# A change to a kernel

A Trainium2 kernel in raw Bass. Each change is traced through the code before it is run; then its result is given, and at the end why.

## The inputs

From the reference program:

~~~python
kernel_name = 'mk_gps_d2_gnn_r32_e562d3'
~~~

The reference program's inputs, by name, type and shape:

~~~text
x: float32 [625, 256]
src: int32 [20000]
dst: int32 [20000]
L0_gnn_W_l: float32 [256, 256]
L0_gnn_W_r: float32 [256, 256]
L0_gnn_att: float32 [4, 64]
L0_gnn_bias: float32 [256]
L0_gnn_gamma: float32 [256]
L0_gnn_beta: float32 [256]
L0_mix_ln1_g: float32 [256]
L0_mix_ln1_b: float32 [256]
L0_mix_Wx: float32 [256, 256]
L0_mix_bx: float32 [256]
L0_mix_Wq: float32 [32, 4]
L0_mix_Wk: float32 [32, 4]
L0_mix_Wv: float32 [32, 32]
L0_mix_Wo: float32 [256, 256]
L0_mix_bo: float32 [256]
L0_mix_ln2_g: float32 [256]
L0_mix_ln2_b: float32 [256]
L0_mix_W1: float32 [256, 1024]
L0_mix_b1: float32 [1024]
L0_mix_W2: float32 [1024, 256]
L0_mix_b2: float32 [256]
L0_ffn_gate_w: float32 [256, 16]
L0_ffn_gate_b: float32 [16]
L0_ffn_w1: float32 [16, 256, 512]
L0_ffn_w2: float32 [16, 256, 512]
L0_ffn_w3: float32 [16, 512, 256]
L1_gnn_Wq: float32 [256, 256]
L1_gnn_bq: float32 [256]
L1_gnn_Wk: float32 [256, 256]
L1_gnn_bk: float32 [256]
L1_gnn_Wv: float32 [256, 256]
L1_gnn_bv: float32 [256]
L1_gnn_Wskip: float32 [256, 256]
L1_gnn_bskip: float32 [256]
L1_gnn_Wgate: float32 [1, 768]
L1_gnn_bgate: float32 [1]
L1_gnn_ln_w: float32 [256]
L1_gnn_ln_b: float32 [256]
L1_gnn_prelu_a: float32 []
L1_mix_kln_weight: float32 [8, 1, 32]
L1_mix_kln_bias: float32 [8, 1, 32]
L1_mix_vln_weight: float32 [8, 1, 32]
L1_mix_vln_bias: float32 [8, 1, 32]
L1_ffn_ln1_w: float32 [256]
L1_ffn_ln2_w: float32 [256]
L1_ffn_wq: float32 [256, 256]
L1_ffn_wk: float32 [128, 256]
L1_ffn_wv: float32 [128, 256]
L1_ffn_wo: float32 [256, 256]
L1_ffn_router_w: float32 [8, 256]
L1_ffn_w1: float32 [8, 682, 256]
L1_ffn_w2: float32 [8, 256, 682]
L1_ffn_w3: float32 [8, 682, 256]
~~~

## The kernel

This version passes the check below. Parts that the changes do not touch are left out, as marked.

~~~python
from contextlib import ExitStack
import numpy as np
import concourse.bass as bass
from concourse import mybir
ALU = mybir.AluOpType
ACT = mybir.ActivationFunctionType
AX = mybir.AxisListType
F32 = mybir.dt.float32
BF16 = mybir.dt.bfloat16
F32R = mybir.dt.float32r
FP16 = mybir.dt.float16
I32 = mybir.dt.int32
U32 = mybir.dt.uint32
N, D, E = 625, 256, 20000
P, T = 125, 5
K2 = D // 128
CHUNKS = [(0, 375, (0, 1, 2)), (375, 250, (3, 4))]
H = 4
# ... lines 19 to 46 left out
CW = HALF + 1
# ... lines 48 to 52 left out
VECS = [["att", "ln1_g", "ln1_b", "bo", "ln2_g", "ln2_b", "b2", "g_bias", "g_gamma", "g_beta"],
# ... lines 54 to 56 left out
V_GATEB = len(VECS[0]) * D
V_SIZE0 = V_GATEB + NE0
V_BGATE = len(VECS[1]) * D
V_PRELU = V_BGATE + 1
V_SIZE = V_PRELU + 1
# ... lines 62 to 73 left out
SLOTS = 128
# ... lines 75 to 82 left out
UNITS1 = [TILES1[:4], TILES1[4:]]
NBLK1 = (2 * N - NE1) // SLOTS + NE1
# ... lines 85 to 102 left out
    before = 16 * SINGLE * G * (1 - which) + 8 * (j - SINGLE * G + odd * (1 - 2 * which))
    return g * (8 * G) + before
class Chain:
    def __init__(self, eng, sem, base=0):
        self.eng, self.sem, self.base, self.n = eng, sem, base, 0
    def note(self, ins):
        self.n += 1
        return ins.then_inc(self.sem, 1)
    def fence(self):
        self.eng.wait_ge(self.sem, self.base + self.n)
    def link(self, ins):
        self.note(ins)
        self.fence()
ARENA = 18436
def build(nc, x_in, src_in, dst_in, rows_in, vec0_in, vec1_in, fb_in, w0_in, w1_in, w2_in, mixw_in, exp0_in,
          exp0o_in, exp1_in, exp1o_in, exp1r_in, rope_in, out):
    ctx = ExitStack()
    with ctx:
        sems = {}
        def sem(name):
            if name not in sems:
                sems[name] = ctx.enter_context(nc.semaphore(name))
            return sems[name]
        def sb(name, shape, dt=F32):
            return ctx.enter_context(nc.sbuf_tensor(name, shape, dt))
        xl_tab = nc.dram_tensor("xl_tab", [N, D], F32).ap()
        row_tab = [nc.dram_tensor(f"row_tab{i}", [N, D], F32).ap() for i in range(2)]
# ... lines 130 to 132 left out
        vec = sb("vec", [128, V_SIZE])
# ... lines 134 to 137 left out
        ident = sb("ident", [128, 128])
# ... lines 139 to 143 left out
        x, xn, tc = (sb(n, [P, T, D]) for n in ("x", "xn", "tc"))
        tab, tde = sb("tab", [P, 2, T, D]), sb("tde", [P, 2, T, D])
        ta, tb, td, te = tab[:, 0, :, :], tab[:, 1, :, :], tde[:, 0, :, :], tde[:, 1, :, :]
        xlr = sb("xlr", [P, T, 2 * D])
        fmaps = sb("fmaps", [128, 4, K2, N])
        fa, fb_, fc, fd = (fmaps[:, i, :, :] for i in range(4))
        kvbd = sb("kvbd", [NBLK * KR, D])
        ckv = sb("ckv", [128, K2, 128])
        stats, mv, rstd = sb("stats", [P, T, 6]), sb("mv", [P, T, 2]), sb("rstd", [P, T])
# ... lines 153 to 155 left out
        lg, pr = sb("lg", [P, T, NE0]), sb("pr", [P, T, NE0])
        rsum, rinv = sb("rsum", [P, T]), sb("rinv", [P, T])
# ... lines 158 to 162 left out
        nblocks, first, upto = sb("nblocks", [P, NE0]), sb("first", [P, NE0]), sb("upto", [P, NE0])
# ... lines 164 to 168 left out
        before = sb("before", [P, P], BF16)
# ... lines 170 to 175 left out
        node_id = sb("node_id", [P, T, 2], FP16)
        topw = sb("topw", [P, T, 2])
        wstored = sb("wstored", [P, T, 2])
# ... lines 179 to 184 stand in the diff
        tiny = sb("tiny", [P, 1])
        edge_ids = sb("edge_ids", [P, 3, EC], I32)
        srci, dsti, celli = (edge_ids[:, w, :] for w in range(3))
# ... lines 188 to 236 left out
        SDENSE = [(0, 1), (5, 6), (2, 3), (4, 1), (0, 6)]
# ... lines 238 to 279 left out
        banks = [ctx.enter_context(nc.psum_tensor(f"bank{b}", [128, 512], F32)) for b in range(BANKS)]
# ... lines 281 to 289 left out
        def Vt(layer, name, width=D):
            i = VECS[layer].index(name) * D
            return vec[0:P, i:i + width]
        def W(name, k):
            o, c = WOFF[name]
            return wres[:, k, o:o + c]
# ... lines 296 to 298 left out
        def got(eng, name):
            b, n, _ = ticket[name if isinstance(name, tuple) else (name,)]
            eng.wait_ge(full[b], n)
            return banks[b], free[b]
# ... lines 303 to 306 left out
        def read_out(eng, *key):
            last = {}
            for name, (b, _, n) in ticket.items():
                if name[:len(key)] == key:
                    last[b] = max(last.get(b, 0), n)
            assert last, key
            for b, n in last.items():
                eng.wait_ge(free[b], n)
# ... lines 315 to 317 left out
        steps = [(m, h) for m in range(T) for h in range(H)]
# ... lines 319 to 337 left out
        def _(pe):
            def group(name):
                b = ring["at"] % ring["n"]
                ring["at"] += 1
                return bank_for(name, b)
# ... lines 343 to 352 left out
            def to_fm(name, src):
                for k in range(K2):
                    for c, (off, w, tiles) in enumerate(CHUNKS):
                        bank, done = group((name, k, c))
                        for t in tiles:
# ... lines 358 to 363 stand in the diff
                    for k in range(ks):
                        mm = pe.matmul(bank[0:P, 0:width], f[:, k, t * P:(t + 1) * P], rhs(k),
                                       start=(k == 0), stop=(k == ks - 1))
                    mm.then_inc(done, 1)
            def linear_fm(name, f, weights, m_tiles, ks=K2):
                for m in range(m_tiles):
                    for c, (off, w, _) in enumerate(CHUNKS):
                        bank, done = group((name, m, c))
                        for k in range(ks):
                            mm = pe.matmul(bank[:, 0:w], W(weights, k)[:, m * 128:(m + 1) * 128],
                                           f[:, k, off:off + w], start=(k == 0), stop=(k == ks - 1))
                        mm.then_inc(done, 1)
            pe.wait_ge(sem("ident"), 2)
            pe.wait_ge(sem("xn"), T)
# ... lines 378 to 570 left out
            def experts(name, nblk, units, w_in, w_out, n_out):
# ... lines 572 to 602 left out
                def output(b, s):
# ... lines 604 to 606 left out
                    flat = [x for tiles in units for x in tiles]
# ... lines 608 to 620 left out
                def combine(b, s):
                    k = b - (nblk - KEPT[name])
                    pe.wait_ge(sem(name + "_ids"), nblk)
                    pe.wait_ge(sem(name + "_xsT"), nblk)
                    pe.wait_ge(sem(name + "_ycopied"), b + 1)
                    pe.wait_ge(sem("spread"), kept_before(name) + k + 1)
                    for t in range(T):
                        pe.matmul(kept_sum(t), row_hots[:, k, t * P:(t + 1) * P], y_of(k, s), start=(k == 0),
                                  stop=True, skip_group_check=True).then_inc(sem("combined"), 1)
# ... lines 630 to 650 left out
            for c, (off, w, tiles) in enumerate(CHUNKS):
                pe.wait_ge(sem("xn"), T + tiles[-1] + 1)
# ... lines 653 to 671 left out
            pe.wait_ge(sem("xn"), 3 * T)
# ... lines 673 to 688 left out
            attend("l1", l1_scores, lambda t, h: xlr[:, t, h * HD:h * HD + VW], all_tiles)
            pe.wait_ge(sem("cmix"), 1)
            for k in range(K2):
                bank, done = group(("ckv", k))
                for t in range(T):
# ... lines 694 to 711 stand in the diff
            def l2_scores(i, m, h):
                for c, off, w, _ in chunks_upto(m + 1):
                    bank, done = group(("l2", "s", i, c))
                    pe.matmul(bank[0:P, 0:w], fq[:, h % 2, h // 2, m * P:(m + 1) * P], fc[:, 0, off:off + w],
                              start=True, stop=True).then_inc(done, 1)
            attend("l2", l2_scores, lambda t, h: td[:, t, (h // 2) * HD:(h // 2) * HD + VW], causal_tiles)
            read_out(pe, "l2", "agg")
# ... lines 719 to 726 stand in the diff
            experts("e1", NBLK1, UNITS1,
                    lambda s, q, k, m, rows: exw[:, s, (q * 2 + k) * HID1 + m * HT1:(q * 2 + k) * HID1 + m * HT1 + rows],
                    lambda s, m: exo_r[:, s, :] if m == 5 else exo[0:HT1, s, m * D:(m + 1) * D], 2)
        @block.vector
# ... lines 731 to 740 stand in the diff
                for _ in range(3):
                    own.link(v.tensor_tensor(sq, dst, dst, ALU.mult))
                    own.link(v.scalar_tensor_tensor(sq, sq, -0.5, val, ALU.mult, ALU.mult))
                    own.link(v.scalar_tensor_tensor(dst, sq, 1.5, dst, ALU.add, ALU.mult))
            def layernorm(src, dst, eps, done, stats_of=range(T)):
                for t in stats_of:
                    own.note(v.bn_stats(stats[:, t, :], src[:, t, :]))
                own.fence()
                for t in range(T):
                    own.note(v.bn_aggr(mv[:, t, :], stats[:, t, :]))
                own.fence()
                inverse_root(rstd[:, :], mv[:, :, 1], 1.0, eps)
                for t in range(T):
                    v.tensor_scalar(dst[:, t, :], src[:, t, :], mv[:, t, 0:1], rstd[:, t:t + 1], ALU.subtract,
                                    ALU.mult).then_inc(done[0], 1)
                dve.wait_ge(done[0], done[1])
            def affine(dst, layer, g, b, done):
                own.link(v.tensor_tensor(dst[:, :, :], dst[:, :, :], V(layer, g), ALU.mult))
                v.tensor_tensor(dst[:, :, :], dst[:, :, :], V(layer, b), ALU.add).then_inc(done, 1)
# ... lines 760 to 778 stand in the diff
            def row_sums(r):
                return banks[T + r][0:P, 0:len(PIECES[r]) * D]
# ... lines 781 to 793 left out
            def add_rows(g, *pieces):
                s = g % 2
                dve.wait_ge(sem(f"gathered{s}"), (g // 2 + 1) * (G * 16))
                for r in pieces:
# ... lines 798 to 801 left out
                    ins = v.tensor_tensor(piece, piece, row_sums(r), ALU.add)
                    if r < NP - 1:
                        ins.then_inc(sem("z_read"), 1)
# ... lines 805 to 826 left out
            def onehot_columns(g, s, columns):
                for j in columns:
                    at = bass.ds(g * G + j, 1)
                    v.tensor_scalar(oh_dst[s][:, j, :], iota_n[:, :], dstf[:, at], None, ALU.is_equal)
                    ins = v.tensor_scalar(oh_src[s][:, j, :], iota_n[:, 0:CW], srcf[:, at], src_step[:, at],
# ... lines 832 to 909 left out
            layernorm(x, xn, 1e-5, (sem("xn"), T))
# ... lines 911 to 922 left out
            for t in range(T):
                bank, freed = got(dve, ("lr", t))
                v.tensor_copy(xlr[:, t, :], bank[0:P, :]).then_inc(freed, 1)
# ... lines 926 to 930 left out
            v.tensor_tensor(xr_lo, xr, xr_hi.bitcast(F32), ALU.subtract).then_inc(sem("xr_parts"), 1)
            layernorm(xn, ta, 1e-5, (sem("ln"), T))
            dve.wait_ge(sem("vec0_in"), 16)
            affine(ta, 0, "ln1_g", "ln1_b", sem("mixh"))
# ... lines 935 to 961 left out
            v.tensor_tensor(q4, q4, spread(qst), ALU.subtract).then_inc(sem("qshift"), 1)
# ... lines 963 to 983 left out
            for c, (off, w, _) in enumerate(CHUNKS):
                bank, freed = got(dve, ("qkv", 1, c))
                v.tensor_copy(fb_[:, 1, off:off + w], bank[:, 0:w]).then_inc(freed, 1)
            add_rows(2, 1, 2)
            score_rows(2)
            for t in range(T):
                bank, freed = got(dve, ("attn", t))
                v.tensor_tensor(tb[:, t, :], bank[0:P, 0:D], tb[:, t, :], ALU.add).then_inc(freed, 1)
            read_out(dve, "attn")
            layernorm(tb, ta, 1e-5, (sem("ln"), 2 * T))
            dve.wait_ge(sem("vec0b_in"), 16)
            affine(ta, 0, "ln2_g", "ln2_b", sem("h2"))
# ... lines 996 to 1001 left out
            def add_mix(*tiles):
                for t in tiles:
                    bank, freed = got(dve, ("m2", t))
                    v.tensor_tensor(tb[:, t, :], bank[0:P, 0:D], tb[:, t, :], ALU.add).then_inc(freed, 1)
# ... lines 1006 to 1021 left out
            v.tensor_tensor(xl_lo, xl, xl_hi.bitcast(F32), ALU.subtract).then_inc(sem("xl_parts"), 1)
# ... lines 1023 to 1046 left out
            def normalize(name, m, guard, dst):
                cols = slice(m * H, (m + 1) * H)
                dve.wait_ge(sem(name + "_prob"), (m + 1) * H)
# ... lines 1050 to 1053 left out
                dve.wait_ge(sem(name + "_sum"), (m + 1) * H)
# ... lines 1055 to 1078 left out
            def from_banks(name, mask, scale, tiles_of):
                def take(i, m, h):
# ... lines 1081 to 1090 left out
                    else:
                        dve.sem_inc(sem(name + "_max"), 1)
                return take
            def table_maxima(m):
                dve.wait_ge(sem(f"sdense{m}"), 32 * len(PARTS))
                first, second = (sdense[q] for q in SDENSE[m])
                v.tensor_tensor(first, first, second, ALU.max).then_inc(sem("merged"), 1)
# ... lines 1098 to 1104 left out
            def average(m):
# ... lines 1106 to 1108 left out
                v.tensor_scalar(tc[:, m, :], te[:, m, :], 0.0, None, ALU.min).then_inc(sem("elu_min"), 1)
# ... lines 1110 to 1130 left out
            def norm_again(*tiles):
# ... lines 1132 to 1137 left out
                for t in tiles:
                    v.tensor_scalar(xn[:, t, :], x[:, t, :], mv[:, t, 0:1], rstd[:, t:t + 1], ALU.subtract, ALU.mult)\
                        .then_inc(sem("xn"), 1)
# ... lines 1141 to 1158 left out
            read_out(dve, "l0", "agg")
            dve.wait_ge(sem("xn"), 2 * T)
            def route(name, gate_name, ne, nblk, bias, eps):
# ... lines 1162 to 1168 stand in the diff
                    read_out(dve, gate_name, t)
                    own.link(v.max(top8[:, t, :], lg[:, t, 0:ne]))
                    own.note(v.max_index(topi[:, t, :], top8[:, t, :], lg[:, t, 0:ne]))
                own.fence()
# ... lines 1173 to 1194 left out
                v.tensor_tensor(rank[:, :, 0:ne], bank[0:P, 0:T * NE0].rearrange("p (t e) -> p t e", t=T)[:, :, 0:ne],
                                first[:, 0:ne].unsqueeze(1).to_broadcast([P, T, ne]), ALU.add).then_inc(freed, 1)
# ... lines 1197 to 1209 left out
                def shift_logits():
# ... lines 1211 to 1215 left out
                def shares():
# ... lines 1217 to 1222 left out
                    own.link(v.tensor_scalar(rsum[:, :], rsum[:, :], eps, None, ALU.add))
                    own.link(v.reciprocal(rinv[:, :], rsum[:, :]))
                    own.note(v.tensor_scalar(slot_cols[:, :], slot_at[:, :], stored_slots, None, ALU.add))
                    v.tensor_tensor(wtop[:, :, :], wtop[:, :, :], rinv[:, :].unsqueeze(2).to_broadcast([P, T, 2]),
                                    ALU.mult).then_inc(sem(name + "_routed"), 1)
                    dve.wait_ge(sem(name + "_routed"), 4)
# ... lines 1229 to 1235 stand in the diff
                    after(dve, sem(name + "_shift"), b)
                    base = FOLDS * b + (FOLDS * (NBLK0 - PLAIN) if name == "e1" else 0) - FOLDS * PLAIN
                    here = sel[:, s, :, :]
# ... lines 1239 to 1246 left out
                    def fold(k, ins):
                        ins.then_inc(sem("folds"), 1)
# ... lines 1249 to 1266 left out
                def step(b, q):
# ... lines 1268 to 1273 left out
                    for j, tiles in enumerate(units):
                        buf = j if nu == 2 else s
                        dve.wait_ge(sem(name + "_silu"), b * nu + (j + 1))
                        for i0, m0, n, rows in runs(tiles):
                            ins = v.tensor_tensor(hid[0:rows, s, m0:m0 + n, :],
# ... lines 1279 to 1281 left out
                        ins.then_inc(sem(name + "_mul"), 1)
# ... lines 1283 to 1287 left out
                def spread_rows(b):
# ... lines 1289 to 1292 left out
                    first, second = (f.rearrange("p (t n) -> p n t", t=T) for f in (row_hots[:, k, :], other_hots))
# ... lines 1294 to 1297 left out
                    first = row_hots[:, k, :]
                    v.tensor_tensor(first, first, other_hots, ALU.add).then_inc(sem("spread"), 1)
# ... lines 1300 to 1306 left out
                shift_logits()
                node_ids(0, 0)
                select(1, 1)
                node_ids(1, 1)
                select(2, 0)
# ... lines 1312 to 1317 stand in the diff
                        own.note(v.tensor_scalar(nmask[:, m, :], cnt[:, m, :], -1.0, -BIG, ALU.is_lt, ALU.mult))
                    own.fence()
# ... lines 1320 to 1322 left out
                copy_y(nblk - 1, (nblk - 1) % 2)
# ... lines 1324 to 1335 left out
            shift_logits, shares = route("e0", "gate0", NE0, NBLK0, vec[0:P, V_GATEB:V_GATEB + NE0], 0.0)
            experts("e0", NBLK0, UNITS0, shift_logits, shares, lambda t: own.note(v.bn_stats(stats[:, t, :], x[:, t, :])))
            layernorm(x, xn, 1e-5, (sem("xn"), 3 * T), stats_of=())
            from_fm("xnT2", fa)
            for c, (off, w, _) in enumerate(CHUNKS):
                bank, freed = got(dve, ("gq", 1, c))
                for rows, to in halves(1, off, w):
                    ins = v.tensor_scalar(to, bank[rows, 0:w], fbias[rows, FB_BQ + 1:FB_BQ + 2], None, ALU.add)
                ins.then_inc(freed, 1)
# ... lines 1345 to 1349 left out
            for t in range(T):
                bank, freed = got(dve, ("gvs", t))
                v.tensor_tensor(xlr[:, t, :], bank[0:P, :], Vt(1, "bv", 2 * D), ALU.add)\
# ... lines 1353 to 1365 stand in the diff
                elif i == 1:
                    own.link(v.tensor_scalar(hstat[:, 0, :], hstat[:, 0, :], 1.0 / DH, None, ALU.mult))
                    own.link(v.tensor_tensor(heads(td), heads(xn), hb(0), ALU.subtract))
                elif i == 2:
                    own.link(v.tensor_tensor(tc[:, :, :], td[:, :, :], td[:, :, :], ALU.mult))
                elif i == 3:
                    own.link(v.tensor_reduce(hstat[:, 1, :], heads(tc), AX.X, ALU.add))
                elif i == 4:
                    inverse_root(hstat[:, 2, :], hstat[:, 1, :], 1.0 / (DH - 1), 0.0)
                elif i == 5:
                    own.link(v.scalar_tensor_tensor(hstat[:, 1, :], hstat[:, 1, :], 1.0 / (DH - 1), hstat[:, 2, :],
# ... lines 1377 to 1382 stand in the diff
                    own.link(v.tensor_tensor(tc[:, :, :], td[:, :, :], V(1, "vln_w"), ALU.mult))
                elif i == 10:
                    own.link(v.tensor_tensor(tc[:, :, :], tc[:, :, :], V(1, "vln_b"), ALU.add))
                elif i == 12:
                    own.link(v.tensor_tensor(td[:, :, :], td[:, :, :], V(1, "kln_w"), ALU.mult))
# ... lines 1388 to 1442 stand in the diff
            attend("l2", from_banks("l2", lambda m, off, w: lower[:, (T - 1 - m) * P + off:(T - 1 - m) * P + off + w],
                                    HD ** -0.5, causal_tiles),
                   causal_tiles, lambda o, a: v.tensor_copy(o, a), te)
            from_fm("yT", fa)
            for t in range(T):
# ... lines 1448 to 1466 stand in the diff
                    for c, (off, w, _) in enumerate(CHUNKS):
                        bank, freed = got(act, (name, m, c))
                        a.activation(f[:, m, off:off + w], bank[:, 0:w], func, bias=fbias[:, bias + m:bias + m + 1])\
                            .then_inc(freed, 1)
            def hot_rows(g, s, late):
                act.wait_ge(sem(f"rows{s}"), g * 8 + (16 - 8 * s))
                after(act, sem("z_made"), g * NP - NP)
                for t in range(T + 1):
                    if t < T:
                        a.activation(apart[late, s][:, t, :], edge_row[late, s][0:P, :], ACT.Abs,
                                     bias=node_neg[:, t:t + 1]).then_inc(sem("apart"), 1)
                    if t > 0:
                        act.wait_ge(sem("apart"), g * T + t)
                        ins = a.activation(hot[late, s][:, t - 1, :], apart[late, s][:, t - 1, :], ACT.Relu,
                                           scale=-1.0, bias=1.0)
                ins.then_inc(sem("rows_hot"), 1)
            def read_counts(segment):
# ... lines 1484 to 1487 left out
                for m in range(T):
                    ins = a.activation(to[:, m, :], banks[m][0:P, 0:CW], ACT.Copy)
                ins.then_inc(sem("counts_read"), 1)
            def split_counts(segment):
                counts, steps = split_buffers(segment)
# ... lines 1493 to 1519 left out
            a.activation(te[:, :, 0:32], te[:, :, 0:32], ACT.Exp).then_inc(sem("qexp"), 1)
            hot_rows(2, 0, 0)
            for c, (off, w, _) in enumerate(CHUNKS):
                bank, freed = got(act, ("qkv", 0, c))
                a.activation(fb_[:, 0, off:off + w], bank[:, 0:w], ACT.Copy).then_inc(freed, 1)
# ... lines 1525 to 1536 left out
            def attend(name, tiles_of):
                def exponentials(i):
# ... lines 1539 to 1542 left out
                    a.activation(prob[:, i % 3, 0:w], masked[:, i % 3, 0:w], ACT.Exp, bias=rneg[:, i:i + 1],
                                 scale=-1.0, accum_out=rden[:, i:i + 1]).then_inc(sem(name + "_prob"), 1)
                def turned_out(i):
                    if i >= 3:
                        act.wait_ge(sem(name + "_sum"), i - 2)
                    for c, off, w, _ in chunks_upto(tiles_of(steps[i][0])):
                        bank, freed = got(act, (name, "pT", i, c))
                        a.activation(probT[:, i % 3, off:off + w], bank[0:P, 0:w], ACT.Copy).then_inc(freed, 1)
# ... lines 1551 to 1560 left out
                    return
                for i in range(len(steps) + 2):
                    if i < len(steps):
# ... lines 1564 to 1569 stand in the diff
            def shares(name, ne):
                act.wait_ge(sem(name + "_sh"), 1)
                a.activation(pr[:, :, 0:ne], lg[:, :, 0:ne], ACT.Exp).then_inc(sem(name + "_exp"), 1)
                a.activation(topw[:, :, :], topw[:, :, :], ACT.Exp).then_inc(sem(name + "_exp"), 1)
            def experts(name, nblk, units):
                nu = len(units)
                def copy_turned(b, s):
                    act.wait_ge(sem(name + "_turned"), b + 1)
                    after(act, sem(name + "_hid"), (b - 1) * nu)
                    a.activation(xsT[:, s, :, :], banks[0][:, 0:2 * SLOTS].rearrange("p (k n) -> p k n", k=K2),
                                 ACT.Copy).then_inc(sem(name + "_xsT"), 1)
                def store(b, s):
                    act.wait_ge(sem(name + "_ycopied"), b + 1)
                    act.dma_start(slot_y[bass.ds(b * SLOTS, SLOTS), :], ys[:, s, :])\
                        .then_inc(sem(f"{name}_stored{s}"), 16)
                def step(b, q):
                    s = q % 2
                    static = isinstance(b, int)
                    if static and b == 4 + (nblk - 8) // 4 * 4:
                        fetch_info()
                    if not (static and b + 1 >= nblk):
                        copy_turned(b + 1, 1 - s)
                    for j, tiles in enumerate(units):
                        buf = j if nu == 2 else s
                        act.wait_ge(sem(name + "_hid"), b * nu + (j + 1))
                        after(act, sem(name + "_mul"), b * nu + (j - 1))
                        for i0, m0, n, rows in runs(tiles):
                            ins = a.activation(silu[0:rows, buf, i0:i0 + n, :],
                                               banks[1 + buf][0:rows, i0 * SLOTS:(i0 + n) * SLOTS]
                                               .rearrange("p (m n) -> p m n", n=SLOTS), ACT.Silu)
                        ins.then_inc(sem(name + "_silu"), 1)
                    if not (static and (b == 0 or b - 1 >= nblk - KEPT[name])):
                        store(b - 1, 1 - s)
                    if static and b == 3:
                        act.wait_ge(sem(name + "_routed"), 4)
                        act.dma_start(slot_rows[0].rearrange("(p c) -> p c", p=P),
                                      slotf[:, :, :].rearrange("p j t -> p (j t)"))\
                            .then_inc(sem("x_in"), 16)
                        act.dma_start(slot_rows[1].rearrange("(p c) -> p c", p=P),
                                      wtop[:, :, :].rearrange("p t j -> p (t j)"))\
                            .then_inc(sem("x_in"), 16)
                def fetch_info():
                    act.wait_ge(sem("x_in"), 16 * len(PARTS) + 32 * (1 + int(name[1])))
                    for w in range(2):
                        act.dma_start(row_info[:, w, :], slot_rows[w].partition_broadcast(128))\
                            .then_inc(sem("wlr_in"), 16)
                copy_turned(0, 0)
                block_steps(act, nblk, step)
# ... lines 1618 to 1633 left out
            for m in range(T):
                a.activation(cnt[:, m, :], cnt[:, m, :], ACT.Ln, bias=tiny[:, :]).then_inc(sem("log_met"), 1)
# ... lines 1636 to 1641 left out
            for c, (off, w, _) in enumerate(CHUNKS):
                bank, freed = got(act, ("gq", 0, c))
                for rows, to in halves(0, off, w):
                    ins = a.activation(to, bank[rows, 0:w], ACT.Identity, bias=fbias[rows, FB_BQ:FB_BQ + 1])
# ... lines 1646 to 1658 stand in the diff
        def _(pool):
            p = nc.gpsimd
            own = Chain(pool, sem("pool_own"))
            own.note(p.memset(ident[:, :], 0.0))
# ... lines 1663 to 1666 left out
            p.affine_select(out=ident[:, :], in_=ident[:, :], compare_op=ALU.not_equal, fill=1.0, base=0,
                            pattern=[[-1, 128]], channel_multiplier=1).then_inc(sem("ident"), 2)
# ... lines 1669 to 1700 left out
            for q in range(4):
                ins = p.memset(block32[32 * q:32 * q + 32, 32 * q:32 * q + 32], 1.0)
            ins.then_inc(sem("blocks"), 1)
# ... lines 1704 to 1709 left out
            def scatter(g, b, j):
# ... lines 1711 to 1713 left out
                pool.sem_inc(sem("pool_turn"), 1)
# ... lines 1715 to 1718 left out
            def turn(g, b):
                pool.wait_ge(sem("indices"), g + 1)
                pool.wait_ge(sem("scored"), g - 1)
                pool.sem_inc(sem("pool_turn"), 1)
# ... lines 1723 to 1750 left out
            def choices(name, tab, nblk):
                def gather_rows(b, q):
                    pool.wait_ge(sem(name + "_ids"), b + 1)
                    after(pool, sem(name + "_turned"), b - 3)
                    pool.sem_inc(sem("pool_turn"), 1)
# ... lines 1756 to 1760 left out
                for s in range(2):
                    pool.wait_ge(sem(f"{name}_stored{s}"), 16 * ((nblk - KEPT[name] + 1 - s) // 2))
# ... lines 1763 to 1773 left out
        def _(sp):
# ... lines 1775 to 1800 left out
            sp.dma_start(vec[:, 0:V_FIRST], vec0_in[0:V_FIRST].partition_broadcast(128)).then_inc(sem("vec0_in"), 16)
# ... lines 1802 to 1835 left out
            sp.wait_ge(sem("l0_max"), H)
# ... lines 1837 to 1859 left out
            def store_rows(name, tab, src):
                for rows in PARTS:
                    sp.dma_start(tab.rearrange("(t p) d -> p t d", p=P)[rows], src[rows, :, :])\
                        .then_inc(sem(name + "_tab"), 16)
            sp.wait_ge(sem("xn"), 2 * T)
            store_rows("e0", row_tab[0], xn)
            expert_weights("e0", NBLK0, 1, exp0_in, [exp0o_in])
            sp.wait_ge(sem("e0_routed"), 3)
            sp.dma_start(wres[:, :, 0:W_SIZES[1]], w1_in).then_inc(sem("w1_in"), 16)
            sp.dma_start(vec[:, 0:V_SIZE], vec1_in.partition_broadcast(128)).then_inc(sem("vec1_in"), 16)
# ... lines 1870 to 1877 stand in the diff
                for rows in PARTS:
                    sp.dma_start(out[t * P:(t + 1) * P, :][rows], x[rows, t, :]).then_inc(sem("out"), 16)
            sp.wait_ge(sem("out"), T * 16 * len(PARTS))
def kernel(**inputs):
# ... lines 1882 to 1892 left out
    l1 = [a["L1_gnn_bv"], a["L1_gnn_bskip"], a["L1_gnn_Wgate"], a["L1_gnn_ln_w"], a["L1_gnn_ln_b"],
# ... lines 1894 to 1904 left out
    def expert(win, wgate, wout, rows):
        n_exp, _, hidden = win.shape
# ... lines 1907 to 1911 left out
    exp0, exp0o, _ = expert(a["L0_ffn_w1"], a["L0_ffn_w2"], a["L0_ffn_w3"], HT0)
# ... lines 1913 to 1938 left out
    for name, v in arrays.items():
        v = np.ascontiguousarray(v)
        in_map[f"in_{name}"] = v
        args.append(nc.dram_tensor(f"in_{name}", v.shape, mybir.dt.from_np(v.dtype), kind="ExternalInput").ap())
    args.append(nc.dram_tensor("out_x", (N, D), F32, kind="ExternalOutput").ap())
    build(nc, *args)
    return run_bass_kernel_spmd(nc, [in_map], core_ids=[0]).results[0]["out_x"]
~~~

## The check

Each version is built for the chip and then run in the instruction-level simulator with its race detector on. The run must end, and the outputs must be finite and agree with the reference within bounds. A version can fail by a data race, a semaphore race, a deadlock, NaN or inf, wrong values, a read of memory that it has not written, or a refusal by the build. The simulator fills memory that was never written with NaN and refuses most reads of bytes that still belong to an earlier tile. The race detector takes semaphore waits and drains, with what follows from them, as order. Queue order serves between TensorE's matmuls and transposes, except in the row-tile case below; on another engine it does not order a compute instruction's write after an earlier compute instruction's read, whatever the distance. It also counts as data races, when nothing orders them, two engines on one PSUM bank and 32-partition quadrant, reads included; two matmuls from different row tiles of one tiling mode into one bank and quadrant; and two Pool instructions in which different Q7 cores both read or both write the same 16 partitions, the cores being counted from each operand's start partition. A wait on an engine's compute instruction covers its earlier compute instructions. Most reads of SBUF or PSUM bytes last written under another tensor's name are refused, padding included.

## Change 1, to the kernel above

~~~diff
--- before.py
+++ after.py
@@ -179,6 +179,7 @@
         slot_at, slot_cols = sb("slot_at", [128, 8]), sb("slot_cols", [128, 8])
         slot_rel = sb("slot_rel", [P, 2 * T])
         ids = sb("ids", [SLOTS, 4, 1], I32)
+        twice = sb("twice", [P, 2 * T])
         gpart, gate = sb("gpart", [P, 3, T]), sb("gate", [P, T])
         rneg, rden, rrec = (sb(n, [P, T * H]) for n in ("rneg", "rden", "rrec"))
         rneg_a = sb("rneg_a", [P, T * H])
@@ -358,6 +359,14 @@
                             mm = pe.transpose(bank[:, t * P - off:t * P - off + P],
                                               src[:, t, k * 128:(k + 1) * 128], ident[0:P, 0:P])
                         mm.then_inc(done, 1)
+            def turned(name, src, c):
+                off, w, tiles = CHUNKS[c]
+                for k in range(K2):
+                    bank, done = group(name + (k,))
+                    for t in tiles:
+                        mm = pe.transpose(bank[:, t * P - off:t * P - off + P], src[:, t, k * 128:(k + 1) * 128],
+                                          ident[0:P, 0:P])
+                    mm.then_inc(done, 1)
             def linear_tm(name, f, rhs, width, ks=K2):
                 for t in range(T):
                     bank, done = group((name, t))
@@ -694,18 +703,30 @@
                     mm = pe.matmul(bank[:, 0:128], td[:, t, k * 128:(k + 1) * 128], tc[:, t, k * 128:(k + 1) * 128],
                                    start=(t == 0), stop=(t == T - 1))
                 mm.then_inc(done, 1)
-            read_out(pe, "ckv")
+            pe.wait_ge(sem("x_mixed"), 1)
+            outs = []
             for t in range(T):
                 bank, done = group(("cout", t))
+                outs.append((bank, done))
+                pe.matmul(bank[0:P, 0:D], ident[0:P, 0:P], x[:, t, :], start=True, stop=True, skip_group_check=True)
+            read_out(pe, "ckv")
+            for t, (bank, done) in enumerate(outs):
                 for k in range(K2):
                     mm = pe.matmul(bank[0:P, k * 128:(k + 1) * 128], fa[:, k, t * P:(t + 1) * P], ckv[:, k, :],
-                                   start=True, stop=True)
+                                   start=False, stop=True, skip_group_check=True)
                 mm.then_inc(done, 1)
-            pe.wait_ge(sem("ah"), 1)
-            to_fm("ahT", ta)
-            read_out(pe, "ahT")
-            for name, tiles in (("aq", K2), ("aqr", K2), ("ak", 1), ("akr", 1)):
-                linear_fm(name, fa, name, tiles)
+            for c, (off, w, tiles) in enumerate(CHUNKS):
+                pe.wait_ge(sem("ah"), tiles[-1] + 1)
+                turned(("ahT", c), ta, c)
+                for k in range(K2):
+                    read_out(pe, "ahT", c, k)
+                for name, m_tiles in (("aq", K2), ("aqr", K2), ("ak", 1), ("akr", 1)):
+                    for m in range(m_tiles):
+                        bank, done = group((name, c, m))
+                        for k in range(K2):
+                            mm = pe.matmul(bank[:, 0:w], W(name, k)[:, m * 128:(m + 1) * 128], fa[:, k, off:off + w],
+                                           start=(k == 0), stop=(k == K2 - 1))
+                        mm.then_inc(done, 1)
             linear_tm("av", fa, lambda k: W("av", k), 128)
             pe.wait_ge(sem("roped"), 10)
             read_out(pe, "av")
@@ -719,8 +740,9 @@
             to_fm("yT", te)
             read_out(pe, "yT")
             linear_tm("ao", fa, lambda k: W("ao", k), D)
-            pe.wait_ge(sem("flat"), 1)
-            to_fm("flatT", ta)
+            for c, (off, w, tiles) in enumerate(CHUNKS):
+                pe.wait_ge(sem("weighed"), tiles[-1] + 1)
+                turned(("flatT", c), ta, c)
             read_out(pe, "flatT")
             linear_tm("gate1", fa, lambda k: W("gate1", k), NE1)
             ranks("e1", NE1)
@@ -731,10 +753,14 @@
         def _(dve):
             own = Chain(dve, sem("dve_own"))
             v = nc.vector
-            def inverse_root(dst, src, times, plus):
+            def inverse_root(dst, src, times, plus, second=None):
                 n = dst.shape[1]
                 val, bits, sq = root[:, 0, 0:n], root[:, 1, 0:n], root[:, 2, 0:n]
-                own.link(v.tensor_scalar(val, src, times, plus, ALU.mult, ALU.add))
+                if second is None:
+                    own.link(v.tensor_scalar(val, src, times, plus, ALU.mult, ALU.add))
+                else:
+                    own.note(v.tensor_scalar(val[:, 0:n // 2], src, times, plus, ALU.mult, ALU.add))
+                    own.link(v.tensor_scalar(val[:, n // 2:n], src, second[0], second[1], ALU.mult, ALU.add))
                 own.link(v.tensor_scalar(bits.bitcast(I32), val.bitcast(I32), 1, None, ALU.logical_shift_right))
                 own.link(v.tensor_scalar(dst.bitcast(I32), bits.bitcast(I32), -1.0, float(0x5F3759DF), ALU.mult,
                                          ALU.add))
@@ -760,19 +786,14 @@
             def mean_square(src, junk, t):
                 own.note(v.tensor_tensor_reduce(junk[:, t, :], src[:, t, :], src[:, t, :], 1.0 / D, 0.0, ALU.mult,
                                                 ALU.add, rsum[:, t:t + 1]))
-            def mean_square_of_normed():
-                own.link(v.tensor_tensor(rsum[:, :], rstd[:, :], rstd[:, :], ALU.mult))
-                own.link(v.tensor_tensor(rsum[:, :], rsum[:, :], mv[:, :, 1], ALU.mult))
-            def rmsnorm(src, dst, weight, done):
-                inverse_root(rstd[:, :], rsum[:, :], 1.0, 1e-6)
-                for t in range(T):
-                    ins = v.scalar_tensor_tensor(dst[:, t, :], src[:, t, :], rstd[:, t:t + 1], Vt(1, weight), ALU.mult,
-                                                 ALU.mult)
-                ins.then_inc(done, 1)
             def from_fm(name, dst):
                 for c, (off, w, _) in enumerate(CHUNKS):
                     bank, freed = got(dve, (name, 1, c))
                     v.tensor_copy(dst[:, 1, off:off + w], bank[:, 0:w]).then_inc(freed, 1)
+            def chunk_from_fm(name, dst, c):
+                off, w, _ = CHUNKS[c]
+                bank, freed = got(dve, (name, c, 1))
+                v.tensor_copy(dst[:, 1, off:off + w], bank[:, 0:w]).then_inc(freed, 1)
             def copy_indices(g, b):
                 v.tensor_copy(idx_ring[:, b % 4, :, :], edge_ids[:, :, bass.ds(g * G, G)]).then_inc(sem("indices"), 1)
             att_rows = banks[T + NP - 1][0:P, D:2 * D]
@@ -1162,7 +1183,7 @@
                 for t in range(T):
                     bank, freed = got(dve, (gate_name, t))
                     if bias is None:
-                        ins = v.tensor_copy(lg[:, t, 0:ne], bank[0:P, 0:ne])
+                        ins = v.tensor_scalar(lg[:, t, 0:ne], bank[0:P, 0:ne], rstd[:, t:t + 1], None, ALU.mult)
                     else:
                         ins = v.tensor_tensor(lg[:, t, 0:ne], bank[0:P, 0:ne], bias, ALU.add)
                     ins.then_inc(freed, 1)
@@ -1229,7 +1250,7 @@
                     own.link(v.scalar_tensor_tensor(wstored[:, :, :], slotf[:, :, :].rearrange("p j t -> p t j"),
                                                     stored_slots, wtop[:, :, :], ALU.is_lt, ALU.mult))
                 return shift_logits, shares
-            def experts(name, nblk, units, shift_logits, shares, then):
+            def experts(name, nblk, units, shift_logits, shares, then, beside=None):
                 nu = len(units)
                 def select(b, s):
                     after(dve, sem(name + "_nodes"), b - 1)
@@ -1312,6 +1333,8 @@
                 shares()
                 node_ids(2, 2)
                 select(3, 1)
+                if beside is not None:
+                    beside()
                 block_steps(dve, nblk, step)
                 if name == "e0":
                     for m in range(T):
@@ -1353,13 +1376,41 @@
                     .then_inc(freed, 1)
             heads = lambda a: a[:, :, :].rearrange("p t (h c) -> p (t h) c", h=NBLK)
             hb = lambda r: hstat[:, r, :].unsqueeze(2).to_broadcast([P, T * NBLK, DH])
-            def gate_parts(t):
-                skip = xlr[:, t, D:2 * D]
-                own.link(v.tensor_tensor(ta[:, t, :], skip, te[:, t, :], ALU.subtract))
-                for j, (a, w) in enumerate(((skip, "wg_skip"), (te[:, t, :], "wg_rst"), (ta[:, t, :], "wg_diff"))):
-                    own.note(v.tensor_tensor_reduce(tb[:, t, :], a, Vt(1, w), 1.0, 0.0, ALU.mult, ALU.add,
-                                                    gpart[:, j, t:t + 1]))
-                    own.fence()
+            skip_weight, rst_weight, junk = tb[:, 0, :], tb[:, 1, :], tb[:, 2, :]
+            skip = lambda t: xlr[:, t, D:2 * D]
+            def gate_weights():
+                own.note(v.tensor_tensor(skip_weight, Vt(1, "wg_skip"), Vt(1, "wg_diff"), ALU.add))
+                own.link(v.tensor_tensor(rst_weight, Vt(1, "wg_rst"), Vt(1, "wg_diff"), ALU.subtract))
+            def gate_skip(t):
+                own.link(v.tensor_tensor_reduce(junk, skip(t), skip_weight, 1.0, 0.0, ALU.mult, ALU.add,
+                                                gpart[:, 0, t:t + 1]))
+            def gate_rest(t):
+                own.note(v.tensor_tensor(ta[:, t, :], skip(t), te[:, t, :], ALU.subtract))
+                own.link(v.tensor_tensor_reduce(junk, te[:, t, :], rst_weight, 1.0, 0.0, ALU.mult, ALU.add,
+                                                gpart[:, 1, t:t + 1]))
+            def gate_logits(a, b):
+                own.link(v.tensor_tensor(gate[:, a:b], gpart[:, 0, a:b], gpart[:, 1, a:b], ALU.add))
+                v.tensor_scalar(gate[:, a:b], gate[:, a:b], vec[0:P, V_BGATE:V_BGATE + 1], -80.0, ALU.add, ALU.max)\
+                    .then_inc(sem("glogit"), 1)
+            def gated(n, *tiles):
+                a, b = tiles[0], tiles[-1] + 1
+                dve.wait_ge(sem("gated"), n)
+                own.link(v.tensor_scalar(gate[:, a:b], gate[:, a:b], 1.0, None, ALU.add))
+                own.link(v.reciprocal(gate[:, a:b], gate[:, a:b]))
+                for t in tiles:
+                    own.note(v.scalar_tensor_tensor(te[:, t, :], ta[:, t, :], gate[:, t:t + 1], te[:, t, :], ALU.mult,
+                                                    ALU.add))
+                own.fence()
+                for t in tiles:
+                    own.note(v.bn_stats(stats[:, t, :], te[:, t, :]))
+            def centred(*tiles):
+                own.fence()
+                for t in tiles:
+                    own.note(v.bn_aggr(mv[:, t, :], stats[:, t, :]))
+                own.fence()
+                for t in tiles:
+                    own.note(v.scalar_tensor_tensor(ta[:, t, :], te[:, t, :], mv[:, t, 0:1], Vt(1, "ln_w"),
+                                                    ALU.subtract, ALU.mult))
             def beside_l1(i):
                 if i == 0:
                     own.link(v.tensor_reduce(hstat[:, 0, :], heads(xn), AX.X, ALU.add))
@@ -1377,6 +1428,8 @@
                                                     ALU.mult, ALU.mult))
                     own.link(v.tensor_scalar(hstat[:, 1, :], hstat[:, 1, :], 1e-5, None, ALU.add))
                     own.link(v.reciprocal(hstat[:, 2, :], hstat[:, 1, :]))
+                    gate_weights()
+                    gate_skip(0)
                 elif i == 6:
                     own.link(v.tensor_tensor(heads(td), heads(td), hb(2), ALU.mult))
                 elif i == 8:
@@ -1388,55 +1441,96 @@
                 elif i == 14:
                     v.tensor_tensor(td[:, :, :], td[:, :, :], V(1, "kln_b"), ALU.add).then_inc(sem("cmix"), 1)
                 elif i == 16:
-                    own.link(v.tensor_tensor(x[:, :, :], x[:, :, :], xn[:, :, :], ALU.add))
+                    v.tensor_tensor(x[:, :, :], x[:, :, :], xn[:, :, :], ALU.add).then_inc(sem("x_mixed"), 1)
+                    dve.wait_ge(sem("x_mixed"), 1)
+                elif i in (7, 15):
+                    gate_skip(1 + (i - 7) // 8)
+                elif i == 18:
+                    gate_skip(3)
+                    gate_skip(4)
+                elif i == 19:
+                    gate_rest(3)
+                    gate_logits(0, 4)
+                elif i == 21:
+                    gated(1, 0, 1, 2, 3)
                 elif i >= 9 and (i - 9) % H == 0:
-                    gate_parts((i - 9) // H)
+                    gate_rest((i - 9) // H)
             own.fence()
             attend("l1", from_banks("l1", lambda m, off, w: cnt[:, m, off:off + w], HD ** -0.5, all_tiles),
                    all_tiles, lambda o, a: v.tensor_scalar(o, a, 1e-30, None, ALU.max), te, beside_l1)
-            gate_parts(T - 1)
-            own.link(v.tensor_tensor(gate[:, :], gpart[:, 0, :], gpart[:, 1, :], ALU.add))
-            v.tensor_tensor(gate[:, :], gate[:, :], gpart[:, 2, :], ALU.add).then_inc(sem("glogit"), 1)
+            gate_rest(T - 1)
+            gate_logits(T - 1, T)
             for k in range(K2):
                 bank, freed = got(dve, ("ckv", k))
                 v.scalar_tensor_tensor(ckv[:, k, :], bank[:, 0:128], 1.0 / N, block32[:, :], ALU.mult, ALU.mult)\
                     .then_inc(freed, 1)
-            dve.wait_ge(sem("gated"), 1)
-            for t in range(T):
-                own.note(v.scalar_tensor_tensor(te[:, t, :], ta[:, t, :], gate[:, t:t + 1], te[:, t, :], ALU.mult,
-                                                ALU.add))
+            centred(0, 1, 2, 3)
+            gated(2, T - 1)
+            centred(T - 1)
             own.fence()
-            layernorm(te, ta, 1e-5, (sem("ln"), 3 * T))
-            affine(ta, 1, "ln_w", "ln_b", sem("g1"))
-            for t in range(T):
-                bank, freed = got(dve, ("cout", t))
-                v.tensor_tensor(x[:, t, :], bank[0:P, 0:D], x[:, t, :], ALU.add).then_inc(freed, 1)
-            dve.wait_ge(sem("g1"), 1)
-            own.link(v.tensor_scalar(te[:, :, :], ta[:, :, :], 0.0, vec[0:P, V_PRELU:V_PRELU + 1], ALU.min, ALU.mult))
-            own.link(v.scalar_tensor_tensor(ta[:, :, :], ta[:, :, :], 0.0, te[:, :, :], ALU.max, ALU.add))
-            read_out(dve, "cout")
-            own.link(v.tensor_tensor(x[:, :, :], x[:, :, :], ta[:, :, :], ALU.add))
-            layernorm(x, xn, 1e-5, (sem("xn"), 4 * T))
-            mean_square_of_normed()
-            rmsnorm(xn, ta, "rms1", sem("ah"))
-            from_fm("ahT", fa)
-            dve.wait_ge(sem("rope_in"), 16)
-            for name, f, tiles in (("aq", fb_, K2), ("ak", fc, 1)):
-                for m in range(tiles):
-                    for c, (off, w, _) in enumerate(CHUNKS):
-                        bank, freed = got(dve, (name, m, c))
+            inverse_root(rstd[:, :], mv[:, :, 1], 1.0, 1e-5)
+            def add_prelu(*tiles):
+                for t in tiles:
+                    own.note(v.scalar_tensor_tensor(ta[:, t, :], ta[:, t, :], rstd[:, t:t + 1], Vt(1, "ln_b"), ALU.mult,
+                                                    ALU.add))
+                own.fence()
+                for t in tiles:
+                    own.note(v.tensor_scalar(te[:, t, :], ta[:, t, :], 0.0, vec[0:P, V_PRELU:V_PRELU + 1], ALU.min,
+                                             ALU.mult))
+                    bank, freed = got(dve, ("cout", t))
+                    v.scalar_tensor_tensor(x[:, t, :], ta[:, t, :], 0.0, bank[0:P, 0:D], ALU.max, ALU.add)\
+                        .then_inc(freed, 1)
+                own.fence()
+                for t in tiles:
+                    read_out(dve, "cout", t)
+                    own.note(v.tensor_tensor(x[:, t, :], x[:, t, :], te[:, t, :], ALU.add))
+                own.fence()
+                for t in tiles:
+                    own.note(v.bn_stats(stats[:, t, :], x[:, t, :]))
+            def norm_twice(*tiles):
+                a, b, n = tiles[0], tiles[-1] + 1, len(tiles)
+                own.fence()
+                for t in tiles:
+                    own.note(v.bn_aggr(mv[:, t, :], stats[:, t, :]))
+                own.fence()
+                for t in tiles:
+                    own.note(v.scalar_tensor_tensor(ta[:, t, :], x[:, t, :], mv[:, t, 0:1], Vt(1, "rms1"), ALU.subtract,
+                                                    ALU.mult))
+                both = twice[:, 2 * a:2 * b]
+                inverse_root(both, mv[:, a:b, 1], 1.0, 1e-5, (1.0 + 1e-6, 1e-11))
+                for i, t in enumerate(tiles):
+                    v.tensor_scalar(ta[:, t, :], ta[:, t, :], both[:, n + i:n + i + 1], None, ALU.mult)\
+                        .then_inc(sem("ah"), 1)
+                for i, t in enumerate(tiles):
+                    own.note(v.tensor_scalar(xn[:, t, :], x[:, t, :], mv[:, t, 0:1], both[:, i:i + 1], ALU.subtract,
+                                             ALU.mult))
+            def roped(c):
+                off, w, _ = CHUNKS[c]
+                for name, f, m_tiles in (("aq", fb_, K2), ("ak", fc, 1)):
+                    for m in range(m_tiles):
+                        bank, freed = got(dve, (name, c, m))
                         v.tensor_tensor(f[:, m, off:off + w], bank[:, 0:w], rope[:, 0, off:off + w],
                                         ALU.mult).then_inc(freed, 1)
-                read_out(dve, name)
-                for m in range(tiles):
-                    for c, (off, w, _) in enumerate(CHUNKS):
-                        bank, freed = got(dve, (name + "r", m, c))
+                    for m in range(m_tiles):
+                        bank, freed = got(dve, (name + "r", c, m))
                         v.tensor_tensor(fd[:, m, off:off + w], bank[:, 0:w], rope[:, 1, off:off + w],
                                         ALU.mult).then_inc(freed, 1)
-                        read_out(dve, name + "r", m, c)
+                    for m in range(m_tiles):
+                        read_out(dve, name, c, m)
+                        read_out(dve, name + "r", c, m)
                         for rows, to in (halves(m, off, w) if name == "aq" else [(slice(0, 128), f[:, m, off:off + w])]):
                             v.tensor_tensor(to, f[rows, m, off:off + w], fd[rows, m, off:off + w], ALU.add)\
                                 .then_inc(sem("roped"), 1)
+            add_prelu(0, 1, 2)
+            norm_twice(0, 1, 2)
+            add_prelu(3, 4)
+            chunk_from_fm("ahT", fa, 0)
+            norm_twice(3, 4)
+            dve.wait_ge(sem("rope_in"), 16)
+            chunk_from_fm("ahT", fa, 1)
+            roped(0)
+            dve.wait_ge(sem("roped"), 5)
+            roped(1)
             for t in range(T):
                 bank, freed = got(dve, ("av", t))
                 v.tensor_copy(td[:, t, 0:128], bank[0:P, 0:128]).then_inc(freed, 1)
@@ -1448,19 +1542,29 @@
                 bank, freed = got(dve, ("ao", t))
                 v.tensor_tensor(tb[:, t, :], bank[0:P, 0:D], xn[:, t, :], ALU.add).then_inc(freed, 1)
                 read_out(dve, "ao", t)
+                v.tensor_tensor(ta[:, t, :], tb[:, t, :], Vt(1, "rms2"), ALU.mult).then_inc(sem("weighed"), 1)
+            mean_square(tb, td, 0)
+            chunk_from_fm("flatT", fa, 0)
+            mean_square(tb, td, 1)
+            chunk_from_fm("flatT", fa, 1)
+            for t in range(2, T):
                 mean_square(tb, td, t)
             own.fence()
-            rmsnorm(tb, ta, "rms2", sem("flat"))
-            own.link(v.tensor_tensor(x[:, :, :], x[:, :, :], tb[:, :, :], ALU.add))
-            from_fm("flatT", fa)
+            inverse_root(rstd[:, :], rsum[:, :], 1.0, 1e-6)
+            dve.sem_inc(sem("flat_root"), 1)
             shift_logits, shares = route("e1", "gate1", NE1, NBLK1, None, 1e-9)
-            experts("e1", NBLK1, UNITS1, shift_logits, shares, None)
+            experts("e1", NBLK1, UNITS1, shift_logits, shares, None,
+                    lambda: own.note(v.tensor_tensor(x[:, :, :], x[:, :, :], tb[:, :, :], ALU.add)))
         @block.scalar
         def _(act):
             a = nc.scalar
             def from_fm(name, dst):
                 for c, (off, w, _) in enumerate(CHUNKS):
                     bank, freed = got(act, (name, 0, c))
+                    a.activation(dst[:, 0, off:off + w], bank[:, 0:w], ACT.Copy).then_inc(freed, 1)
+            def chunks_from_fm(name, dst):
+                for c, (off, w, _) in enumerate(CHUNKS):
+                    bank, freed = got(act, (name, c, 0))
                     a.activation(dst[:, 0, off:off + w], bank[:, 0:w], ACT.Copy).then_inc(freed, 1)
             def biased(name, f, bias, func=ACT.Identity, tiles=(0,)):
                 for m in tiles:
@@ -1564,6 +1668,11 @@
                         exponentials(i)
                     if i >= 2:
                         turned_out(i - 2)
+                    if name == "l1" and i == len(steps):
+                        gate_exponentials(0, T - 1, 1)
+            def gate_exponentials(first, end, n):
+                act.wait_ge(sem("glogit"), n)
+                a.activation(gate[:, first:end], gate[:, first:end], ACT.Exp, scale=-1.0).then_inc(sem("gated"), 1)
             def elu_exponentials(m):
                 act.wait_ge(sem("elu_min"), m + 1)
                 a.activation(tc[:, m, :], tc[:, m, :], ACT.Exp).then_inc(sem("elu_exp"), 1)
@@ -1646,13 +1755,14 @@
                 ins.then_inc(freed, 1)
             biased("gk", fc, FB_BK)
             attend("l1", all_tiles)
-            act.wait_ge(sem("glogit"), 1)
-            a.activation(gate[:, :], gate[:, :], ACT.Sigmoid, bias=vec[0:P, V_BGATE:V_BGATE + 1])\
-                .then_inc(sem("gated"), 1)
-            from_fm("ahT", fa)
+            gate_exponentials(T - 1, T, 2)
+            chunks_from_fm("ahT", fa)
             attend("l2", causal_tiles)
             from_fm("yT", fa)
-            from_fm("flatT", fa)
+            chunks_from_fm("flatT", fa)
+            act.wait_ge(sem("flat_root"), 1)
+            for t in range(T):
+                a.activation(te[:, t, :], ta[:, t, :], ACT.Copy, scale=rstd[:, t:t + 1]).then_inc(sem("flat"), 1)
             shares("gate1", NE1)
             experts("e1", NBLK1, UNITS1)
         @block.gpsimd
@@ -1870,8 +1980,8 @@
             sp.wait_ge(sem("e0_added"), T)
             sp.dma_start(rope, rope_in).then_inc(sem("rope_in"), 16)
             read_out(sp, "l2", "agg")
-            sp.wait_ge(sem("flat"), 1)
-            store_rows("e1", row_tab[1], ta)
+            sp.wait_ge(sem("flat"), T)
+            store_rows("e1", row_tab[1], te)
             expert_weights("e1", NBLK1, 2, exp1_in, [exp1o_in, exp1r_in])
             for t in range(T):
                 sp.wait_ge(sem("e1_added"), t + 1)
~~~

### Trace

**1. Hunks in order.**
- `twice [P, 2T]` is added, 40 bytes per partition.
- PE gets `turned`, a transpose by chunk.
- The `cout` banks are preloaded with x through an identity matmul, after `x_mixed`.
- `ahT`, `aq`, `aqr`, `ak` and `akr` go chunk by chunk, with `ah` counting tiles.
- `flatT` goes by chunk on `weighed`.
- `inverse_root` takes a second affine, and `rmsnorm` goes.
- The gate1 logits are scaled by `rstd`, and `experts` gets `beside`.
- The gate is split into skip, rest, logits and gated, with weights and junk in `tb`.
- The DVE tail becomes `add_prelu`, `norm_twice` and `roped(c)`.
- ACT computes the gate by Exp and writes `te`; the e1 table is stored from `te`.

**2. Preloaded cout.** The identity matmul uses `start=True` on columns 0:256. The two later ones use `start=False` on 0:128 and 128:256. The PSUM page of the Trainium skill says such writes add where the bits are set, and the first matmul set them for those columns in the same quadrants. Each group has its own bank, so no other start clears them. The x read follows `x_mixed >= 1`. DVE overwrites x[:, t] only after `got(dve, ("cout", t))`, whose increment rides on a later PE matmul. Ordered.

**3. Gate algebra.** skip·(wg_skip+wg_diff) + rst·(wg_rst−wg_diff) equals the old three-term sum. Exp(−z) with z ≥ −80 is at most about 5.5e34; adding 1 and taking the reciprocal stays finite. The schedule by i:
- 5: weights and skip 0
- 7: skip 1
- 9: rest 0
- 13: rest 1
- 15: skip 2
- 17: rest 2
- 18: skips 3 and 4
- 19: rest 3, then the logits of tiles 0 to 3
- 21: gated

The old code needed i = 21 for tile 3, so the loop gets there. Whether the `normalize` of tile 3 precedes i = 19 lies in lines left out. ACT's wait at its i = 20 is for `glogit` 1, which DVE gives at 19, and `gated` 1 comes back before 21.

**4. Norm algebra.** ta = (te−mean)·ln_w, then ·rstd + ln_b: the same layernorm. The double norm is 1/sqrt(var + 1e-6·(var+1e-5)) = 1/sqrt(var·(1+1e-6) + 1e-11), matching `(1.0 + 1e-6, 1e-11)`. For tiles 0 to 2, `both` is 6 wide and `val[:, 0:3]` and `val[:, 3:6]` are both written; columns 3+i scale ta and columns i scale xn. For tiles 3 and 4 it is 4 wide, at columns 6:10. `rstd` is untouched between the two `add_prelu` calls.

**5. add_prelu.** te (min part) is noted, and x = max(ta,0) + bank has a single PSUM input. A fence and `read_out(dve, "cout", t)` cover both before x += te. The stats are fenced at the head of `norm_twice`. Closed by those lines.

**6. fa reuse.** DVE and ACT write fa chunk 0 after the full count of ("ahT", 0, k). Those transposes follow all cout matmuls on PE, so the wait covers their fa reads. Chunk 1 touches columns 375:625, while the aq matmuls of chunk 0 read 0:375.

**7. Ring supply.** Chunk 0 takes 2 + 6 = 8 groups. DVE waits for ("ahT", 1, 1) before `roped(0)` frees any of the aq banks. With 8 banks in the ring, ahT(1, k) lands on the freed ahT(0, k) banks. A smaller ring would put it on an unfreed aq bank and stall. The ring size at that point is in lines left out, so this stays open.

**8. roped(0), fd.** Order on DVE, with off = 0 and w = 375:
- aq: `f` mults for m = 0, 1, to fb_, each with `freed`.
- aqr: mults into `fd[:, 0, 0:375]`, then `fd[:, 1, 0:375]`.
- m = 0: `read_out` of aq and aqr, then two adds reading `fd[rows, 0, 0:375]`, each incrementing `roped`.
- m = 1: `read_out` of its mults, which precede the m = 0 adds, then two adds.
- ak: `got(dve, ("ak", 0, 0))`, mult to fc.
- akr: `got(dve, ("akr", 0, 0))`, mult **writing** `fd[:, 0, 0:375]`.

Does anything order that write after the m = 0 adds that read the same bytes? The adds signal only `roped`. The first DVE wait on `roped` is `dve.wait_ge(sem("roped"), 5)`, after all of `roped(0)`. The m = 1 `read_out` waits on increments given before the adds.

**9. A path through PE?** `got` on ak and akr waits for PE's `done`. PE's waits before those matmuls are on `ah`, on ahT being read out, and on `free` of a ring bank. DVE waits for ("ahT", 1, 1), which PE issues after those matmuls, before `roped(0)` starts, so every `free` that lets them go is raised before the rope adds, and PE's own wait on `roped` (10) comes after `av`. So there is no path for any ring size that does not stall.

**10. What the removed block held.** The old code ran `read_out(dve, name)` once per name between the `f` mults and the fd writes. For "ak" that waited on a DVE mult issued after every aq add, and so covered their fd reads. In the new order the ak product is awaited only after akr has already written fd. The same pair recurs in `roped(1)` on 375:625: its wait for 5 precedes its own adds. The check states that queue order does not order a write after an earlier read on this engine.

**11. Tail.** `weighed` counts 3 and 5 against the tile ends. ACT's te write follows `flat_root`, which follows linked DVE work and, through ao, PE's yT reads of te. x += tb in `beside` is noted and touches only x and tb. The root scales the logits linearly, so gate1 agrees.

**12. Weighing.** The algebra and the PSUM accumulation hold. The ring question would stall only if fewer than eight banks are in rotation, which the printed lines do not show. The fd overwrite by the akr product, unordered after the aq adds' reads, exists on every schedule. The forecast is a data race in SBUF on `fd`, within the first call of `roped`.

Verdict before the run: it fails with a data race (chance of passing: 5 in 100).

### Result

The version failed with a data race.

~~~text
RaceCondition: Single-core race (core 0)
WRITE(fmaps) without proper synchronization with prior op READ(fmaps) which is DVE instruction #1545, but this WRITE is only synchronized with DVE instructions through #1544.
Prior Instruction I-7374 : DVE TensorTensor wait:S[free5]>=26 out=[dt.float32@arena_set+1250:[[18436, 64], [1, 375]]] in=[dt.float32@fmaps_set+1250:[[5000, 64], [1, 375]], dt.float32@fmaps_set+3750:[[5000, 64], [1, 375]]] op=AluOpType.add  update:S[roped]++1
Current Instruction I-7383 : DVE TensorTensor wait:S[full0]>=38 out=[dt.float32@fmaps_set+3750:[[5000, 128], [1, 375]]] in=[dt.float32@bank0_set:[[512, 128], [1, 375]], dt.float32@arena_set+625:[[18436, 128], [1, 375]]] op=AluOpType.mult  update:S[free0]++1
~~~

## Trying a fix

Steps 8 to 10 found this. Read I-7374 (#1545) is the first aq add of chunk 0; write I-7383 is the akr product into fd at fmaps+3750, covered only through #1544. A repair can await four more `roped` counts before each akr product, in both chunks.

~~~diff
--- before.py
+++ after.py
@@ -1512,4 +1512,6 @@
                         v.tensor_tensor(f[:, m, off:off + w], bank[:, 0:w], rope[:, 0, off:off + w],
                                         ALU.mult).then_inc(freed, 1)
+                    if name == "ak":
+                        dve.wait_ge(sem("roped"), 5 * c + 4)
                     for m in range(m_tiles):
                         bank, freed = got(dve, (name + "r", c, m))
~~~

Each chunk raises `roped` four times for aq and once for ak, which agrees with the totals 5 and 10 already awaited. Waits for 4 and 9 therefore cover every aq read of fd before akr overwrites it. The adds need nothing later, so no cycle arises, and the ak increment follows the wait. The count rests on `halves` giving two pieces, likely from those totals. A second fault in the rewritten tail, not yet reached, is the main risk. Chance of passing: 80 in 100.

The patched version passed the check.

The pass confirms that the two waits, for 4 and for 9, close the `fd` overwrite in both chunks, and that no second fault showed in the check; the patched version was not run on a chip. The patch cures the fault. It holds each `akr` product until the `aq` adds of its chunk have finished, while the `ak` product keeps its place. That `halves` gives two pieces was inferred from the totals. The wait for 9 was not tested alone.

## Why change 1 failed

The check's rule decides: queue order on DVE does not order a write after an earlier read. Before the change, the `read_out(dve, name)` for "ak" stood between the `aq` adds and the next `fd` writes.

Harm on a chip is not settled. The VectorE page of the Trainium skill measures stale same-engine reads after writes, removed by one intervening op; here a write follows a read, with several instructions between.

The trace in hindsight. The forecast was right, by the right cause. Steps 8 to 10 decided it, and they hold.

Recounted: 2 + 6 = 8 groups per chunk, `both` at columns 6:10, exp(80) about 5.5e34.

Step 7 left the ring size open. The message puts `akr` on bank 0 and has the first add wait on `free5` for the `aqr` m = 0 product, three groups earlier, which fits a ring of eight. The patched version ran to the end, so no stall came.

Step 3's position of the `normalize` of tile 3 rested on left-out lines. The patched version keeps that schedule and passes, so it is closed too.

To carry over. When a scratch buffer is reused across loop passes and a wait on a product is moved or removed, check that some wait or drain before the next write covers the last reads of that buffer, since signals from the products alone do not cover the adds issued after them.
